# A change to a kernel

A Trainium2 kernel in raw Bass. Each change is traced through the code before it is run; then its result is given, and at the end why.

## The inputs

From the reference program:

~~~python
kernel_name = 'mk_decoder_preln_d1_seqx_r4_e17f54'
~~~

The reference program's inputs, by name, type and shape:

~~~text
x: float32 [4, 512, 512]
ctx_2048: float32 [4, 512, 512]
L0_attn_wq: float32 [512, 2048]
L0_attn_wk: float32 [512, 512]
L0_attn_wv: float32 [512, 512]
L0_attn_wo: float32 [2048, 512]
L0_ffn_Wg: float32 [512, 8]
L0_ffn_W1: float32 [8, 512, 704]
L0_ffn_W3: float32 [8, 512, 704]
L0_ffn_W2: float32 [8, 704, 512]
L0_ffn_sw1: float32 [512, 704]
L0_ffn_sw3: float32 [512, 704]
L0_ffn_sw2: float32 [704, 512]
~~~

## The kernel

This version passes the check below. Parts that the changes do not touch are left out, as marked.

~~~python
import numpy as np
import concourse.bass as bass
from concourse import mybir
from contextlib import ExitStack
NT, D, NB, TB = 16, 512, 4, 4
NG, HG, DH = 8, 4, 64
NE, CAP, HID = 8, 256, 704
EPS = 1e-5
BIG = 1e30
NU = NG * NB
NH = 4 * NU
NP, UP, NR = 17, 11, 6
NEP = NU // 2
# ... lines 14 to 19 stand in the diff
    def wait_ge(self, sem, value):
        if self.seen.get(id(sem), 0) < value:
            self.engine.wait_ge(sem, value)
            self.seen[id(sem)] = value
def slots():
    side = {}
    def plan(s, stage, b, i=0):
        side.setdefault(s, []).append((stage, b, i))
    first = ("route_turn", "cross_turn", "logits", "choose", "place", "cross_product")
    for b in range(NB):
        s = 16 * (b - 1)
        for i in range(TB):
            plan(s - 13 + i if b else s - 3 + i // 2, "stats2", b, i)
            plan(s + 1 + i, "cross_turn", b, i)
            plan(s + 2 + i, "cross_product", b, i)
            plan(s - 1 + i, "cross_round", b, i)
            plan(s + 7 + i // 2, "norm3", b, i)
            plan(s + 9 + i // 2, "route_turn", b, i)
        plan(s - (7 if b else 2), "norm2", b)
# ... lines 39 to 53 left out
def maxima():
    return [8 * (m // 3) + 3 + m % 3 for m in range(NCTX)]
def background():
    return [61 + 4 * j for j in range(NCTX)]
def decoder(nc, x_in, ctx_in, wqkv_in, wo_in, wg_in, wf_in, ident_in, mask_in, rope_in, ksin_in, rank_in, tri_in, out):
    F32, F32R, BF16 = mybir.dt.float32, mybir.dt.float32r, mybir.dt.bfloat16
    I32, U32 = mybir.dt.int32, mybir.dt.uint32
    ALU, ACT, AX = mybir.AluOpType, mybir.ActivationFunctionType, mybir.AxisListType
    with ExitStack() as root:
        scope = [root]
        def sem(name):
            return root.enter_context(nc.semaphore(name))
        def sb(name, shape, dt=F32):
            return scope[-1].enter_context(nc.sbuf_tensor(name, shape, dt))
        bank = [root.enter_context(nc.psum_tensor(f"bank{i}", [128, 512], F32)) for i in range(8)]
        X = sb("X", [128, NT, D])
        XT = [sb(f"XT{b}", [128, 2, 4, 512], F32R) for b in range(2)]
        ident = sb("ident", [128, 128])
# ... lines 72 to 75 left out
        wam = sb("wam", [128, NCTX, 4])
        wsc = sb("wsc", [128, 2, 4 * NCTX])
# ... lines 78 to 88 left out
        ql = sb("ql", [128, 2, 512], F32R)
# ... lines 90 to 134 left out
        Graw = sb("Graw", [128, 4, 8])
        rank = sb("rank", [128, 8])
        tri = sb("tri", [128, 128])
        trib = sb("trib", [128, 128], BF16)
        oneb = sb("oneb", [128, 128], BF16)
        lg = sb("lg", [128, 32])
        le = sb("le", [128, NT * 8])
        lq = sb("lq", [128, 32])
        lp = sb("lp", [128, 32])
        ohb = sb("ohb", [128, 32], BF16)
        cum = sb("cum", [128, 5, 8], BF16)
        sm = sb("sm", [128, 4, 4])
        kp = sb("kp", [128, NT])
        gk = sb("gk", [128, NT])
        gs = sb("gs", [128, NT])
        sidx = sb("sidx", [128, NT], U32)
        gidx = sb("gidx", [128, NT], U32)
        XE = XN[:, :, :].rearrange("p (z i) d -> p z i d", z=2)
# ... lines 153 to 158 stand in the diff
        d_ident, d_tab, d_wq, d_wo, d_kr, d_kt, d_k, d_zero, d_scat, d_out = (
            sem(f"d_{n}") for n in ("ident", "tab", "wq", "wo", "kr", "kt", "k", "zero", "scat", "out"))
        d_q = [sem(f"d_q{i}") for i in range(4)]
        d_ring = [sem(f"d_ring{i}") for i in range(NR)]
        d_cw = [sem(f"d_cw{i}") for i in range(3)]
        d_by = [sem(f"d_by{i}") for i in range(2)]
        d_keep = sem("d_keep")
        d_saved = sem("d_saved")
        d_again = [sem(f"d_again{i}") for i in range(3)]
        d_xe = [sem(f"d_xe{i}") for i in range(2)]
        d_oe = [sem(f"d_oe{i}") for i in range(2)]
        d_g = [sem(f"d_g{i}") for i in range(len(G))]
        p_xt, p_q, p_kv, p_vt, p_s, p_pt, p_pv, p_ao = (
            sem(f"p_{n}") for n in ("xt", "q", "kv", "vt", "s", "pt", "pv", "ao"))
        p_turn, p_prod, p_logits, p_lt, p_place, p_up, p_down = (
            sem(f"p_{n}") for n in ("turn", "prod", "logits", "lt", "place", "up", "down"))
        a_xt, a_wq, a_wo, a_kv, a_kh, a_vh, a_qh, a_exp, a_tmp, a_pt, a_o = (
            sem(f"a_{n}") for n in ("xt", "wq", "wo", "kv", "kh", "vh", "qh", "exp", "tmp", "pt", "o"))
        a_scaled, a_kept = sem("a_scaled"), sem("a_kept")
        a_turn, a_lg, a_const, a_piece, a_silu, a_h, a_oe, a_gate = (
            sem(f"a_{n}") for n in ("turn", "lg", "const", "piece", "silu", "h", "oe", "gate"))
# ... lines 180 to 190 stand in the diff
        turns = [x for x in in_order if x[0] in ("context_turn", "cross_turn", "route_turn", "expert_turn")]
        turns += [("expert_turn", m, i) for m in range(1, NE) for i in range(2)]
        turn_at = {x: n for n, x in enumerate(turns)}
        NCT = 4
        rounds = [x for x in in_order if x[0] == "cross_round"]
        begins = {at: j for j, at in enumerate(background())}
        takes = {at: m for m, at in enumerate(maxima())}
        round_at = {x: n for n, x in enumerate(rounds)}
        six = [x for x in in_order if x[0] in ("cross_product", "logits", "choose", "place")]
        six_at = {x: n for n, x in enumerate(six)}
        off = [0, 128, 384, 768]
        NX = 2 * NB
        def set_of(x):
            return 0 if x < 2 * NB - 1 else x - 6
        def bank_of(u, part):
            return bank[6 + (3 * u + part) % 2]
        def wait_part(need, u, part):
            if u < 0:
# ... lines 209 to 253 left out
        def wait_attention(need):
            need.wait_ge(p_ao, NH)
            need.wait_ge(a_o, NH // 2)
            need.wait_ge(v_x, NH)
            need.wait_ge(g_o, NH // 2)
        def wait_piece(need, m, p):
            need.wait_ge(a_piece, NP * m + p + 1)
            if p % 2:
                need.wait_ge(g_piece, 8 * m + p // 2 + 1)
# ... lines 263 to 273 left out
        def wait_wq(need, ep, part):
# ... lines 275 to 278 left out
            if part == 1:
                need.wait_ge(v_wq, ep + 1)
            else:
                need.wait_ge(g_wq, 2 * ep + part // 2 + 1)
        def wait_wo(need, ep, half):
            need.wait_ge(a_wo, 2 * ep + half + 1)
            if half == 0:
                need.wait_ge(g_wo, ep + 1)
            else:
                need.wait_ge(v_wo, ep + 1)
        def wait_wraw(need, ep):
            for part in range(3):
                wait_wq(need, ep, part)
        def wait_q(need, u):
            need.wait_ge(d_q[u % 4], 256 * (u // 4 + 1))
        def wait_xt(need, t):
            need.wait_ge(a_xt, t)
            need.wait_ge(v_xt, t)
        def wait_bank5(need, h, user):
# ... lines 298 to 312 stand in the diff
            stage, b, i = x
            if stage == "context_turn":
                if b == 0:
                    need.wait_ge(p_kv, NU - 1)
                else:
                    need.wait_ge(p_prod, 4 * b)
            elif stage == "cross_turn":
                if b == 0:
                    need.wait_ge(p_kv, NU)
                elif b == 1:
                    wait_attention(need)
                else:
                    need.wait_ge(p_down, 4 * (b - 1))
            elif stage == "route_turn":
                need.wait_ge(p_prod, b * TB + i + 1)
            elif b == 0:
                need.wait_ge(p_down, 2 * 6)
            elif b == 1:
                need.wait_ge(p_logits, NB)
# ... lines 332 to 334 left out
        def tensor_engine(e):
            need = Once(e)
            def turn_tile(src, ps):
                need.wait_ge(d_ident, 16)
                for c in range(4):
                    last = e.transpose(ps[:, tokens(c)], src[:, tokens(c)], ident[:, :])
                return last
            def first_turn(t, k):
                need.wait_ge(v_xn, t + 1)
                turn_tile(xn[xn_of(t)], bank[k]).then_inc(p_xt, 1)
# ... lines 345 to 348 left out
            def scores(h, qb):
                u, j = divmod(h, 4)
                n = 4 * h + 3 - qb
                ps = bank[n % 2]
                k = max(256, (qb + 1) * 128)
                lhs = QT[:, u % 2, j, tokens(qb)]
                wait_q(need, u)
                need.wait_ge(a_kh, u + 1)
                need.wait_ge(g_kl, u + 1)
                need.wait_ge(d_kt, 16 * (u + 1))
                if n < 2:
                    wait_xt(need, 2 * TB)
                else:
                    need.wait_ge(v_mask, n - 1)
                e.matmul(ps[:, 0:k], lhs, KT[:, u % 2, 0, 0:k], start=True, stop=False)
                e.matmul(ps[:, 0:k], lhs, KT[:, u % 2, 1, 0:k], start=False, stop=True).then_inc(p_s, 1)
            def turn_v(u):
                need.wait_ge(a_kv, u + 1)
                if u >= 2:
                    need.wait_ge(v_pt, 12 * u - 18)
                else:
                    wait_xt(need, 5)
                need.wait_ge(d_ident, 16)
# ... lines 372 to 380 stand in the diff
                else:
                    wait_xt(need, 2 * TB)
                for m, (kb, qb) in enumerate(PT_BLOCKS[part]):
                    src = P[:, h % 3, off[qb] + kb * 128:off[qb] + (kb + 1) * 128]
                    last = e.transpose(ps[:, tokens(m)], src, ident[:, :])
                last.then_inc(p_pt, 1)
            def weigh(h):
                u, j = divmod(h, 4)
                ps = bank[5]
                need.wait_ge(a_pt, 3 * h + 3)
                need.wait_ge(v_pt, 3 * h + 3)
                need.wait_ge(a_vh, u + 1)
                need.wait_ge(v_vl, u + 1)
                need.wait_ge(g_pad, 2)
                wait_bank5(need, h + 3, "weigh")
                for kb in range(4):
                    lhs = VS[:, u % 3, kb, :, :].rearrange("p a d -> p (a d)")
                    q = min(kb * 128, 256)
# ... lines 399 to 413 left out
            def attn_out(n):
# ... lines 415 to 417 left out
                ps = bank[7 if late else 5][:, :]
                wait_wo(need, ep, 0)
                need.wait_ge(a_o, 2 * u + 2)
                need.wait_ge(g_o, 2 * u + 2)
# ... lines 422 to 425 left out
                else:
                    need.wait_ge(v_x, n)
# ... lines 428 to 448 left out
            def turn(x):
# ... lines 450 to 464 left out
                elif stage == "cross_turn":
                    need.wait_ge(g_q, round_at["cross_round", b, i] + 1)
# ... lines 467 to 470 left out
                turn_tile(turned_from(x), bank[turn_bank(n)]).then_inc(p_turn, 1)
            def cross_product(b, i):
# ... lines 473 to 477 left out
                for c in range(4):
                    last = three(bank[6][:, :], yh[:, c, tokens(i)], yl[:, c, tokens(i)], CTh[:, c, :], CTl[:, c, :],
                                 c == 0, c == 3)
                last.then_inc(p_prod, 1)
            def logits(b):
# ... lines 483 to 486 left out
                need.wait_ge(g_const, 5)
                wait_bank6(("logits", b, 0))
                for c in range(4):
                    last = three(bank[6][:, :], Gh[:, c, :], Gl[:, c, :], YTh[b % 2][:, c, :], YTl[b % 2][:, c, :],
                                 c == 0, c == 3)
                last.then_inc(p_logits, 1)
            def choose(b):
                need.wait_ge(a_lg, b + 1)
                wait_bank6(("choose", b, 0))
                turn_tile(LG, bank[6]).then_inc(p_lt, 1)
            def place(b):
                need.wait_ge(v_cum, b + 1)
                need.wait_ge(a_const, 2)
                need.wait_ge(g_const, 4)
                wait_bank6(("place", b, 0))
                e.matmul(bank[6][:, 0:32], trib[:, :], ohb[:, :], start=True, stop=False)
                e.matmul(bank[6][:, 0:32], oneb[:, :], cum[:, 0:4, :].rearrange("p i e -> p (i e)"), start=False,
# ... lines 504 to 517 left out
            def ffn(x, k):
# ... lines 519 to 526 left out
                if k < 6:
                    ps = bank[CHUNK_BANK[k % 3]]
# ... lines 529 to 544 left out
                for i in range(2):
                    ps, sl = bank[2 + i][:, :], tokens(i)
# ... lines 547 to 560 left out
            for t in range(TB):
                first_turn(t, t)
            for h in range(-8, NH + 7):
# ... lines 564 to 566 left out
                    scores(h, 3)
                    scores(h, 2)
                if unit < NU:
                    for at in range(3 * k, 3 * k + 2):
                        project(unit, at // 4, at % 4)
                if 0 <= h - 3 < NH:
                    weigh(h - 3)
                if h >= NH - 11:
                    side_slot(h - NH - 15)
                if 0 <= h - 2 < NH:
                    turn_p(h - 2, 0)
                if 0 <= h < NH:
                    scores(h, 1)
                if 0 <= h - 2 < NH:
                    turn_p(h - 2, 1)
                if after_unit and k == 0:
                    turn_v(unit - 1)
                if 0 <= h < NH:
# ... lines 585 to 590 stand in the diff
                    project(unit, (3 * k + 2) // 4, (3 * k + 2) % 4)
                if 0 <= h - 7 < NH:
                    attn_out(h - 7)
                if h < -4:
                    t = h + 12
                    if t >= 6:
# ... lines 597 to 604 stand in the diff
                for k in range(8):
                    side_slot(8 * x + k - 5)
                    ffn(x, k)
            for s in range(8 * (NX - 1) - 5, max(side) + 1):
                side_slot(s)
            for m in range(NE):
                for k in range(8):
                    ffn(NX - 1 + m, k)
                    if k in (1, 2) and m + 1 < NE:
                        turn(("expert_turn", m + 1, k - 1))
            for k in range(8):
                ffn(NX - 1 + NE, k)
        def scalar_engine(e):
            need = Once(e)
            def first_turn(t, k):
                b, i = divmod(t, TB)
                need.wait_ge(p_xt, t + 1)
                if b >= 2:
                    need.wait_ge(p_kv, 13 + b)
                e.activation(XT[b % 2][:, 0, :, tokens(i)], four(bank[k][:, :]), ACT.Copy).then_inc(a_xt, 1)
# ... lines 625 to 643 left out
            def value_hi(u):
                need.wait_ge(p_vt, u + 1)
                if u >= 2:
                    need.wait_ge(v_pt, 12 * u - 15)
                if u >= 3:
                    need.wait_ge(p_pv, 4 * (u - 3) + 4)
                e.activation(VS[:, u % 3, :, 0, :], bank[4][:, 256:512].rearrange("p (i d) -> p i d", i=TB),
                             ACT.Copy).then_inc(a_vh, 1)
            def key_hi(u):
                need.wait_ge(g_k, u + 1)
# ... lines 654 to 656 left out
            def query_hi(u):
                need.wait_ge(g_rot, u + 1)
# ... lines 659 to 667 left out
            def lower_out(h):
                need.wait_ge(p_pv, h + 1)
                need.wait_ge(v_join, h)
                e.activation(Otmp[:, :], bank[5][64:128, :], ACT.Copy).then_inc(a_tmp, 1)
            def pt_hi(h, part):
# ... lines 673 to 675 left out
                e.activation(pt_part(PTh, part), bank[2 + part][:, 0:128 * n].rearrange("p (m n) -> p m n", n=128),
                             ACT.Copy).then_inc(a_pt, 1)
            def scaled(j):
# ... lines 679 to 681 left out
                for c in range(4):
                    k = wsc[:, 1, 4 * j + c:4 * j + c + 1]
                    last = e.activation(y[:, tokens(c)], y[:, tokens(c)], ACT.Copy, scale=k)
                last.then_inc(a_scaled, 1)
            def unscaled(j):
                y = xnx[:, j % 2, :]
                need.wait_ge(g_bq, j + 1)
                for c in range(4):
                    k = wsc[:, 0, 4 * j + c:4 * j + c + 1]
# ... lines 691 to 700 left out
            def turn(x):
# ... lines 702 to 704 left out
                e.activation(turned_into(x)[0], four(bank[turn_bank(n)][:, :]), ACT.Copy).then_inc(a_turn, 1)
            def logits(b):
# ... lines 707 to 711 left out
                e.activation(LG[:, :], bank[6][:, :], ACT.Copy).then_inc(a_lg, 1)
# ... lines 713 to 731 left out
            def ffn(x, k, split):
                m = set_of(x)
                if k < 6:
# ... lines 735 to 742 left out
                    e.activation(hm[0:rows, k % 2, :], bank[CHUNK_BANK[k % 3]][0:rows, 0:256],
# ... lines 744 to 751 left out
                elif k == 7:
                    if NX - 1 <= x < NX - 1 + NE:
                        for i in range(2):
                            need.wait_ge(p_down, 2 * x + i + 1)
                            if m == 1:
                                need.wait_ge(g_t2, len(rounds))
                            else:
                                need.wait_ge(d_oe[i], 16 * (m - 1))
                            e.activation(T2[i], bank[2 + i][:, :], ACT.Copy).then_inc(a_oe, 1)
# ... lines 761 to 763 left out
            for t in range(TB):
                first_turn(t, t)
# ... lines 766 to 768 left out
            for h in range(-8, NH + 7):
# ... lines 770 to 796 left out
                if after_unit and k == 1:
                    key_hi(unit - 1)
                if 0 <= h < NH:
                    exp(h, 0)
                if 0 <= h - 2 < NH:
                    pt_hi(h - 2, 2)
                if after_unit and k == 0:
                    query_hi(unit - 1)
                if 0 <= h - 3 < NH:
                    pair(h - 3)
                if h % 8 == 5 and 0 < h // 8 + 2 <= NSAVE:
                    split_wq(h // 8 + 2, 0)
                if h % 8 == 7 and 0 < h // 8 + 2 <= NSAVE:
                    split_wq(h // 8 + 2, 1)
                if h - 6 in begins:
                    unscaled(begins[h - 6])
                if h - 1 in begins:
                    scaled(begins[h - 1])
                if h < -4:
# ... lines 816 to 822 stand in the diff
            need.wait_ge(d_k, 48)
            need.wait_ge(g_const, 1)
            e.activation(Gh[:, :, 0:8], Graw[:, :, :], ACT.Copy).then_inc(a_const, 1)
            e.activation(trib[:, :], tri[:, :], ACT.Copy).then_inc(a_const, 1)
            for s in (-8, -7, -6):
                side_slot(s)
                for _ in range(min(4, len(pieces))):
                    split_piece(0, pieces.pop(0))
            for x in range(NX - 1):
                for k in range(8):
                    side_slot(8 * x + k - 5)
                    ffn(x, k, x == NX - 2)
            for s in range(8 * (NX - 1) - 5, max(side) + 1):
                side_slot(s)
            need.wait_ge(v_cum, NB)
            e.activation(le[:, :], le[:, :], ACT.Exp).then_inc(a_gate, 1)
            for m in range(NE):
                for k in range(8):
                    ffn(NX - 1 + m, k, True)
# ... lines 842 to 845 left out
        def vector_engine(e):
            need = Once(e)
            own = [0]
            def chain(instruction):
                own[0] += 1
                instruction.then_inc(v_own, 1)
            def after():
                need.wait_ge(v_own, own[0])
# ... lines 854 to 866 left out
            def stats_of(t):
                chain(e.bn_stats(st[:, t, :], X[:, t, :]))
                after()
                chain(e.bn_aggr(mv[:, t, :], st[:, t, :]))
            def normed(dst, t):
                return e.tensor_scalar(dst, X[:, t, :], mv[:, t, 0:1], rstd[:, t:t + 1], ALU.subtract, ALU.mult)
# ... lines 873 to 884 left out
            def first_turn(t, k):
                b, i = divmod(t, TB)
                need.wait_ge(a_xt, t + 1)
                if b >= 2:
                    need.wait_ge(p_kv, 13 + b)
                T = XT[b % 2]
                e.tensor_tensor(T[:, 1, :, tokens(i)], four(bank[k][:, :]), T[:, 0, :, tokens(i)].bitcast(F32),
                                ALU.subtract).then_inc(v_xt, 1)
# ... lines 893 to 906 left out
            def masked(h, qb):
# ... lines 908 to 915 left out
                e.tensor_tensor_reduce(P[:, z, off[qb]:off[qb] + k], bank[n % 2][:, 0:k], mask[:, 512 - k:512], -0.125, BIG,
                                       ALU.add, ALU.min, mn[:, z, qb:qb + 1]).then_inc(v_mask, 1)
            def rotate(u, second, fn):
# ... lines 919 to 921 left out
                if second:
                    need.wait_ge(g_rot, u)
                else:
                    need.wait_ge(a_qh, u)
                    need.wait_ge(g_ql, u)
# ... lines 927 to 929 left out
            def key_cos(u):
# ... lines 931 to 933 left out
                need.wait_ge(g_kl, u)
                e.tensor_tensor(kt1[0:64, :], bank_of(u, 2)[0:64, :], rope[0:64, 0, :], ALU.mult).then_inc(v_k1, 1)
            def value_lo(u):
# ... lines 937 to 939 left out
                e.tensor_tensor(VS[:, u % 3, :, 1, :], bank[4][:, 256:512].rearrange("p (i d) -> p i d", i=TB),
                                VS[:, u % 3, :, 0, :].bitcast(F32), ALU.subtract).then_inc(v_vl, 1)
            def join(h):
                half = slice(64 * (h % 2), 64 * (h % 2) + 64)
                need.wait_ge(a_tmp, h + 1)
                need.wait_ge(g_o, h // 2)
                e.tensor_tensor(Opair[half, :], bank[5][0:64, :], Otmp[:, :], ALU.add).then_inc(v_join, 1)
            def pt_lo(h, part):
                n = len(PT_BLOCKS[part])
                need.wait_ge(a_pt, 3 * h + part + 1)
                need.wait_ge(p_pv, h)
                e.tensor_tensor(pt_part(PTl, part), bank[2 + part][:, 0:128 * n].rearrange("p (m n) -> p m n", n=128),
                                pt_part(PTh, part).bitcast(F32), ALU.subtract).then_inc(v_pt, 1)
            def attn_out(n):
# ... lines 954 to 956 left out
                if n >= 8:
                    need.wait_ge(v_x, n - 7)
                e.tensor_tensor(X[:, t, :], X[:, t, :], bank[7 if n >= NH - 11 else 5][:, :], ALU.add).then_inc(v_x, 1)
            def scales(amax, r, d, least):
                chain(e.tensor_scalar(d, amax, least, None, ALU.max))
                after()
                chain(e.reciprocal(r, d))
                after()
                chain(e.tensor_scalar(r, r, 448.0, None, ALU.mult))
                return e.tensor_scalar(d, d, 1.0 / 448.0, None, ALU.mult)
            def rounded(n, y, r):
                q = T2[n % 2]
                chain(e.tensor_tensor(four(y), four(y), r.unsqueeze(2).to_broadcast([128, 4, 128]), ALU.mult))
                after()
                if n < 2:
                    need.wait_ge(p_kv, NU)
                else:
                    need.wait_ge(g_t2, n - 1)
                chain(e.tensor_scalar(q.bitcast(U32), y.bitcast(U32), 0x7F800000, None, ALU.bitwise_and))
                after()
                e.tensor_scalar(q, q, 2.0 ** -6, 1.5 * 2.0 ** 20, ALU.max, ALU.mult).then_inc(v_q, 1)
            def context_max(m):
# ... lines 979 to 986 stand in the diff
                need.wait_ge(a_scaled, j + 1)
                if j < 2:
                    need.wait_ge(d_zero, 16 * NT)
                else:
                    need.wait_ge(g_bq, j - 1)
                e.tensor_scalar(q.bitcast(U32), y.bitcast(U32), 0x7F800000, None, ALU.bitwise_and).then_inc(v_bm, 1)
            def large_steps_of(j):
                q = Zb[:, j % 2, :]
                need.wait_ge(v_bm, j + 1)
                e.tensor_scalar(q, q, 2.0 ** -6, 1.5 * 2.0 ** 20, ALU.max, ALU.mult).then_inc(v_bq, 1)
            def cross_round(b, i):
                t = b * TB + i
                y = T1[t % 3]
                if t < 3:
                    need.wait_ge(p_kv, NU)
                    need.wait_ge(g_ql, NU)
                else:
                    need.wait_ge(p_turn, turn_at["cross_turn", (t - 3) // TB, (t - 3) % TB] + 1)
# ... lines 1005 to 1007 left out
                if b:
                    need.wait_ge(g_q, round_at["cross_round", b - 1, i] + 1)
                chain(e.tensor_reduce(aam[:, i, :], four(y), AX.X, ALU.max, apply_absolute_value=True))
# ... lines 1011 to 1014 left out
            def turn_lo(x):
# ... lines 1016 to 1019 left out
                e.tensor_tensor(l, four(bank[turn_bank(n)][:, :]), h.bitcast(F32), ALU.subtract).then_inc(v_turn, 1)
            def cross_add(b, i):
                t = b * TB + i
                need.wait_ge(p_prod, t + 1)
                e.tensor_tensor(X[:, t, :], X[:, t, :], bank[6][:, :], ALU.add).then_inc(v_x2, 1)
# ... lines 1025 to 1035 left out
            def wide(v):
                return v.unsqueeze(2).to_broadcast([128, 4, 8])
            def choose(b):
                e3 = le[:, b * 32:b * 32 + 32].rearrange("p (i e) -> p i e", e=8)
                rk = rank[:, :].unsqueeze(1).to_broadcast([128, 4, 8])
                need.wait_ge(p_lt, b + 1)
                after()
                e.tensor_copy(l3, bank[6][:, :].rearrange("p (i n) -> p i n", i=4)[:, :, 0:8]).then_inc(v_lt, 1)
                need.wait_ge(v_lt, b + 1)
                chain(e.tensor_reduce(mx, l3, AX.X, ALU.max))
# ... lines 1046 to 1052 left out
                chain(e.tensor_reduce(em, q3, AX.X, ALU.min))
# ... lines 1054 to 1057 left out
                if b == 0:
                    need.wait_ge(g_const, 4)
# ... lines 1060 to 1065 left out
            def place(b):
# ... lines 1067 to 1070 left out
                e.tensor_tensor(p3, bank[6][:, 0:32].rearrange("p (i e) -> p i e", e=8), q3, ALU.mult).then_inc(v_place, 1)
                need.wait_ge(v_place, b + 1)
                chain(e.tensor_reduce(ps_, p3, AX.X, ALU.add))
# ... lines 1074 to 1083 left out
            def side_slot(s):
                ends = []
                for x in side.get(s, ()):
                    stage, b, i = x
                    if stage == "stats2":
                        need.wait_ge(v_x, last_x(b * TB + i) + 1)
# ... lines 1090 to 1126 left out
            def ffn(x, k, split):
                m = set_of(x)
                if k < 6:
# ... lines 1130 to 1134 left out
                    e.tensor_tensor(hm[0:rows, k % 2, :], hm[0:rows, k % 2, :], bank[CHUNK_BANK[k % 3]][up, cols],
# ... lines 1136 to 1143 left out
                elif k == 7:
                    if not NX - 1 <= x < NX - 1 + NE:
                        for i in range(2):
# ... lines 1147 to 1151 left out
                            e.tensor_tensor(X[:, t, :], X[:, t, :], bank[2 + i][:, :], ALU.add).then_inc(v_x3, 1)
# ... lines 1153 to 1155 left out
            def gates():
                e3 = le[:, :].rearrange("p (t e) -> p t e", e=8)
                need.wait_ge(a_gate, 1)
                chain(e.tensor_reduce(gs[:, :], e3, AX.X, ALU.add))
# ... lines 1160 to 1163 left out
            def combine(t):
# ... lines 1165 to 1168 left out
                e.scalar_tensor_tensor(X[:, t, :], G[k], gk[:, t:t + 1], X[:, t, :], ALU.mult, ALU.add).then_inc(v_out, 1)
# ... lines 1170 to 1173 left out
                first_norm(t)
            for t in range(TB):
                first_turn(t, t)
            split_wq_lo(0)
            for t in range(TB, 2 * TB):
                first_stats(t)
            rstd_of(slice(TB, 2 * TB))
            for t in range(TB, 2 * TB):
                first_norm(t)
            pieces = list(range(NP))
            for h in range(-8, NH + 7):
                unit, k = divmod(h + 8, 4)
                after_unit = 0 < unit <= NU
                if h == 0:
                    split_wo_lo(0)
                if 0 <= h - 1 < NH:
                    inverse_sums(h - 1)
                if h >= 0 and h % 8 == 0 and 0 < h // 8 + 1 <= NSAVE:
# ... lines 1192 to 1198 stand in the diff
                if h - 3 in begins:
                    large_steps_of(begins[h - 3])
                if 0 <= h < NH:
                    masked(h, 3)
                    masked(h, 2)
                if after_unit and k == 0:
                    key_cos(unit - 1)
                if after_unit and k == 1:
                    value_lo(unit - 1)
                if unit < NU and k == 2:
                    rotate(unit, 0, 1)
                if h >= 15 and h % 8 == 7 and h // 8 < NEP:
                    split_wo_lo(h // 8)
                if h >= NH - 11:
                    side_slot(h - NH - 15)
                if 0 <= h < NH:
                    masked(h, 1)
                if 0 <= h - 3 < NH:
                    join(h - 3)
                if 0 <= h - 2 < NH:
                    pt_lo(h - 2, 0)
                if unit < NU and k == 3:
                    rotate(unit, 1, 1)
                if 0 <= h < NH:
                    masked(h, 0)
# ... lines 1224 to 1229 stand in the diff
                    attn_out(h - 7)
                if h < -4:
                    t = h + 12
                    first_turn(t, (4, 5, 0, 1)[t - TB])
                elif h < 0:
                    first_stats(2 * h + 16)
                    first_stats(2 * h + 17)
                if h == -1:
                    rstd_of(slice(2 * TB, 4 * TB))
# ... lines 1239 to 1245 stand in the diff
            for s in (-8, -7, -6):
                side_slot(s)
                for _ in range(min(4, len(pieces))):
                    split_piece(0, pieces.pop(0))
            for x in range(NX - 1):
                for k in range(8):
                    side_slot(8 * x + k - 5)
                    ffn(x, k, x == NX - 2)
            for s in range(8 * (NX - 1) - 5, max(side) + 1):
                side_slot(s)
            gates()
            for m in range(NE):
                for k in range(8):
                    ffn(NX - 1 + m, k, True)
                    if k in (1, 2) and m + 1 < NE:
                        turn_lo(("expert_turn", m + 1, k - 1))
            todo = list(range(NT))
            after()
# ... lines 1264 to 1267 left out
        def gpsimd_engine(e):
            need = Once(e)
            def split_wq_lo(ep, part):
# ... lines 1271 to 1276 left out
                e.tensor_tensor(Wl[:, :, cols], Wraw[:, :, cols], Wh[:, :, cols].bitcast(F32),
                                ALU.subtract).then_inc(g_wq, 1)
            def split_wo_lo(ep):
                need.wait_ge(a_wo, 2 * ep + 1)
                need.wait_ge(p_ao, 8 * ep)
                e.tensor_tensor(Ol[:, 0, :], Oraw[:, 0, :], Oh[:, 0, :].bitcast(F32), ALU.subtract).then_inc(g_wo, 1)
            def normalised(h):
                z = h % 3
                need.wait_ge(v_ri, h + 1)
                for qb in range(4):
                    n = (qb + 1) * 128
                    pq = P[:, z, off[qb]:off[qb] + n]
                    e.tensor_tensor(pq, pq, ri[:, z, qb:qb + 1].to_broadcast([128, n]), ALU.mult).then_inc(g_norm, 1)
            def rotate(u):
# ... lines 1291 to 1293 left out
                e.tensor_tensor(qcs[:, 1, :], qcs[:, 1, :], q2s[:, 0, :], ALU.add).then_inc(g_rot, 1)
            def query_lo(u):
# ... lines 1296 to 1298 left out
                e.tensor_tensor(ql[:, :, :], qcs[:, :, :], qh[:, :, :].bitcast(F32), ALU.subtract).then_inc(g_ql, 1)
            def rotate_key(u):
# ... lines 1301 to 1303 left out
                e.tensor_tensor(krot[rows, :], krot[rows, :], ksin[rows, :], ALU.mult).then_inc(g_ks, 1)
                need.wait_ge(v_k1, u + 1)
                need.wait_ge(g_ks, u + 1)
                e.tensor_tensor(kt1[rows, :], kt1[rows, :], krot[rows, :], ALU.add).then_inc(g_k, 1)
            def key_lo(u):
# ... lines 1309 to 1311 left out
                e.tensor_tensor(KT[0:64, u % 2, 1, :], kt1[0:64, :], KT[0:64, u % 2, 0, :].bitcast(F32),
                                ALU.subtract).then_inc(g_kl, 1)
            def pair(h):
                u, j = divmod(h, 4)
                if j % 2:
# ... lines 1317 to 1321 left out
                    e.tensor_tensor(OTl[:, c, :], Opair[:, :], OTh[:, c, :].bitcast(F32), ALU.subtract).then_inc(g_o, 1)
            def rounded(n, y, d):
                q = T2[n % 2]
                need.wait_ge(v_q, n + 1)
                e.tensor_tensor(y, y, q, ALU.add).then_inc(g_own, 1)
                need.wait_ge(g_own, n + 1)
                e.tensor_tensor(y, y, q, ALU.subtract).then_inc(g_t2, 1)
                need.wait_ge(g_t2, n + 1)
                e.tensor_tensor(four(y), four(y), d.unsqueeze(2).to_broadcast([128, 4, 128]), ALU.mult).then_inc(g_q, 1)
# ... lines 1331 to 1338 left out
            def scatter(b):
                need.wait_ge(v_idx, b + 1)
                need.wait_ge(d_zero, 16 * NT)
                for i in range(TB):
                    e.indirect_dma_start(
                        xd, bass.IndirectOffsetOnAxis(ap=sidx[:, b * TB + i:b * TB + i + 1], axis=0), XN[:, i, :], None,
# ... lines 1345 to 1352 left out
            def split_piece(m, p):
                if p % 2:
# ... lines 1355 to 1357 left out
                    e.tensor_tensor(l, RW[:, (NP * m + p) % NR, :], h.bitcast(F32), ALU.subtract).then_inc(g_piece, 1)
# ... lines 1359 to 1365 left out
            def gather(t):
# ... lines 1367 to 1372 left out
                e.indirect_dma_start(G[k], None, oe,
                                     bass.IndirectOffsetOnAxis(ap=gidx[:, t:t + 1], axis=0)).then_inc(d_g[k], 16)
            e.memset(Zb[:, 0, :], 0.0).then_inc(g_zero, 1)
            e.memset(PTh[:, 1152:1280].bitcast(F32), 0.0).then_inc(g_pad, 1)
            e.memset(PTl[:, 1152:1280].bitcast(F32), 0.0).then_inc(g_pad, 1)
# ... lines 1378 to 1380 left out
            for h in range(-8, NH + 7):
# ... lines 1382 to 1384 left out
                    split_wo_lo(0)
                for part, at in ((0, -10), (2, -7)):
                    ep, rest = divmod(h - at, 8)
                    if rest == 0 and 0 < ep <= NSAVE:
                        split_wq_lo(ep, part)
                if h >= 15 and h % 8 == 7 and h // 8 < NEP:
                    split_wo_lo(h // 8)
                if after_unit and k == 1:
                    query_lo(unit - 1)
                if 0 <= h - 1 < NH:
                    normalised(h - 1)
                if after_unit and k == 0:
                    rotate_key(unit - 1)
                if after_unit and k == 2:
                    key_lo(unit - 1)
                if h >= NH - 11:
                    side_slot(h - NH - 15)
                if 0 <= h - 3 < NH:
# ... lines 1403 to 1412 stand in the diff
                    background_subtract(begins[h - 5])
                if h > NH + 2:
                    for _ in range(2):
                        split_piece(0, pieces.pop(0))
            wait_attention(need)
            e.memset(Gh[:, :, :].bitcast(F32), 0.0).then_inc(g_const, 1)
            e.memset(Gl[:, :, :].bitcast(F32), 0.0).then_inc(g_const, 1)
            e.memset(oneb[:, :], 1.0).then_inc(g_const, 1)
            e.memset(cum[:, 0, :], 0.0).then_inc(g_const, 1)
            need.wait_ge(a_const, 1)
            need.wait_ge(g_const, 2)
            e.tensor_tensor(Gl[:, :, 0:8], Graw[:, :, :], Gh[:, :, 0:8].bitcast(F32), ALU.subtract).then_inc(g_const, 1)
            for s in (-8, -7, -6):
                side_slot(s)
                for _ in range(min(4, len(pieces))):
                    split_piece(0, pieces.pop(0))
            for x in range(NX - 1):
                for k in range(8):
# ... lines 1431 to 1440 left out
        def sync_engine(e):
# ... lines 1442 to 1470 left out
            def turn_keys(u):
                need.wait_ge(a_kv, u + 1)
                need.wait_ge(g_k, u)
                e.dma_start(krot[0:32, :], kvs[32:64, :]).then_inc(d_kr, 16)
                e.dma_start(krot[32:64, :], kvs[0:32, :]).then_inc(d_kr, 16)
            def place_queries(u, lo):
                if lo:
                    need.wait_ge(g_ql, u + 1)
# ... lines 1479 to 1482 left out
                for j in range(HG):
                    for a in range(2):
                        row = 64 * lo + 32 * a
                        e.dma_start(QT[row:row + 32, u % 2, j, :].bitcast(F32),
                                    (ql if lo else qh)[32 * j:32 * j + 32, a, :].bitcast(F32)).then_inc(d_q[u % 4], 16)
            def double_keys(u):
                need.wait_ge(a_kh, u + 1)
                need.wait_ge(g_kl, u + 1)
# ... lines 1491 to 1495 left out
            def load_background(m):
                if 2 <= m < NCTX:
                    need.wait_ge(v_cmax, m - 1)
                elif NCTX <= m < NCTX + 2:
                    need.wait_ge(p_xt, NT)
                elif m > NCTX + 1:
                    need.wait_ge(d_keep, 16 * (m - NCTX - 1))
                else:
                    need.wait_ge(p_xt, 2 * TB)
                e.dma_start(xnx[:, m % 2, :], ctxv[m % NCTX]).then_inc(d_by[m % 2], 16)
# ... lines 1506 to 1517 left out
            def load_piece():
# ... lines 1519 to 1523 left out
                if j < NR:
                    need.wait_ge(p_kv, NU)
                    need.wait_ge(d_keep, 16 * NCTX)
# ... lines 1527 to 1536 left out
            def side_slot(s):
                for x in side.get(s, ()):
                    stage, b, i = x
                    t = b * TB + i
                    if stage == "context_turn" and t + 3 < NCTX:
# ... lines 1542 to 1544 left out
            def store(t):
# ... lines 1546 to 1549 left out
                e.dma_start(ov[t], X[:, t, :]).then_inc(d_out, 16)
            for i in range(TB):
                e.dma_start(X[:, i, :], xv[0, :, i, :]).then_inc(d_x[i], 16)
            e.dma_start(ident[:, :], ident_in).then_inc(d_ident, 16)
            load_wq(0)
            for b in range(1, NB):
                e.dma_start(X[:, b * TB:(b + 1) * TB, :], xv[b]).then_inc(d_x[TB + b], 16)
# ... lines 1557 to 1562 left out
            for h in range(-8, NH + 7):
# ... lines 1564 to 1571 left out
                    double_keys(unit - 1)
                if h % 8 == 3 and 0 < h // 8 + 2 <= NSAVE:
                    load_wq(h // 8 + 2)
                if h % 8 == 4 and 0 < h // 8 + 1 < NSAVE:
                    save_wq(h // 8 + 1)
                for part, at in ((0, -10), (1, -9), (2, -8)):
                    ep, rest = divmod(h - at, 8)
                    if rest == 0 and NSAVE < ep < NEP:
                        load_saved(ep, part)
                if h >= 0 and h % 8 == 0 and 0 < h // 8 < NEP:
                    load_wo(h // 8)
                if h >= NH - 11:
                    side_slot(h - NH - 15)
                if h == 0:
                    load_background(0)
                    load_background(1)
                if takes.get(h - 1, NCTX) < NCTX - 2:
                    load_background(takes[h - 1] + 2)
                if h - 7 in begins:
# ... lines 1591 to 1596 stand in the diff
                if h == NH - 8:
                    for t in range(3):
                        load_cw(t)
                if h == NH:
                    for _ in range(NR):
                        load_piece()
                if h > NH + 2:
                    load_piece()
                    load_piece()
                    pieces -= 2
            wait_attention(need)
            e.dma_start(Graw[:, :, :], wg_in).then_inc(d_k, 16)
            e.dma_start(rank[:, :], rank_in).then_inc(d_k, 16)
            e.dma_start(tri[:, :], tri_in).then_inc(d_k, 16)
            for s in (-8, -7, -6):
                side_slot(s)
                for _ in range(min(4, pieces)):
                    load_piece()
                    pieces -= 1
# ... lines 1616 to 1650 left out
def kernel(**inputs):
# ... lines 1652 to 1664 left out
    wq, wk, wv, wo = (a[f"L0_attn_{n}"] for n in ("wq", "wk", "wv", "wo"))
    halves = [[64 * j + 32 * a + n for j in range(4) for n in range(32)] for a in range(2)]
    wqkv = np.stack([kc(np.concatenate([wq[:, 256 * g:256 * g + 256][:, halves[0] + halves[1]], wk[:, 64 * g:64 * g + 64],
                                        wv[:, 64 * g:64 * g + 64]], axis=1)) for g in range(NG)])
    wog = np.stack([kc(wo[256 * g:256 * g + 256]) for g in range(NG)])
# ... lines 1670 to 1676 left out
    arrays = {
        "x": np.ascontiguousarray(a["x"].reshape(2048, 512)),
        "ctx": np.ascontiguousarray(a["ctx_2048"].reshape(2048, 512)),
        "wqkv": wqkv, "wo": wog,
        "wg": kc(a["L0_ffn_Wg"]), "wf": pieces,
        "ident": np.eye(128, dtype=f), "mask": mask,
# ... lines 1683 to 1687 left out
    args = [nc.dram_tensor(f"in_{k}", v.shape, mb.dt.float32, kind="ExternalInput").ap() for k, v in arrays.items()]
    o = nc.dram_tensor("out", (2048, 512), mb.dt.float32, kind="ExternalOutput").ap()
# ... lines 1690 to 1692 left out
~~~

## The check

Each version is built for the chip and then run in the instruction-level simulator with its race detector on. The run must end, and the outputs must be finite and agree with the reference within bounds. A version can fail by a data race, a semaphore race, a deadlock, NaN or inf, wrong values, a read of memory that it has not written, or a refusal by the build. The simulator fills memory that was never written with NaN and refuses most reads of bytes that still belong to an earlier tile.

## Change 1, to the kernel above

~~~diff
--- before.py
+++ after.py
@@ -14,6 +14,7 @@
 CHUNK_BANK = (4, 5, 7)
 NCTX = 16
 NSAVE = NG
+AT_PEAK = 46
 class Once:
     def __init__(self, engine):
         self.engine, self.seen = engine, {}
@@ -153,6 +154,7 @@
         xd = nc.dram_tensor("xd", (NE * CAP, D), F32).ap()
         kept = nc.dram_tensor("kept", (NCTX * 128, D), F32).ap()
         saved = nc.dram_tensor("saved", (NSAVE, 2, 128, 4, 384), F32).ap()
+        peak = nc.dram_tensor("peak", (4 * NCTX,), F32).ap()
         oe = nc.dram_tensor("oe", (NE * CAP, D), F32).ap()
         G = [XN[:, k, :] for k in range(TB)] + CW + T1
         d_x = [sem(f"d_x{i}") for i in range(TB + NB)]
@@ -180,11 +182,12 @@
         v_own, v_xn, v_xt, v_wq, v_wo, v_ri, v_mask, v_ra, v_rb, v_k1, v_vl, v_join, v_pt, v_x = (
             sem(f"v_{n}") for n in ("own", "xn", "xt", "wq", "wo", "ri", "mask", "ra", "rb", "k1", "vl", "join", "pt", "x"))
         v_bm, v_bq, g_badd, g_bq = sem("v_bm"), sem("v_bq"), sem("g_badd"), sem("g_bq")
+        p_cmax, v_peak, d_peak = sem("p_cmax"), sem("v_peak"), [sem("d_peak_out"), sem("d_peak_in")]
         v_cmax, v_cscale, v_q, v_turn, v_x2, v_xn3, v_lt, v_cum, v_place, v_idx, v_piece, v_hm, v_h, v_x3, v_out = (
             sem(f"v_{n}") for n in ("cmax", "cscale", "q", "turn", "x2", "xn3", "lt", "cum", "place", "idx", "piece",
                                     "hm", "h", "x3", "out"))
-        g_own, g_pad, g_wq, g_wo, g_norm, g_rot, g_ql, g_ks, g_k, g_kl, g_o, g_zero, g_call, g_t2, g_q, g_const, g_piece = (
-            sem(f"g_{n}") for n in ("own", "pad", "wq", "wo", "norm", "rot", "ql", "ks", "k", "kl", "o", "zero", "call", "t2", "q",
+        g_own, g_pad, g_wq, g_wo, g_norm, g_rot, g_ql, g_ks, g_k, g_kl, g_o, g_zero, g_t2, g_q, g_const, g_piece = (
+            sem(f"g_{n}") for n in ("own", "pad", "wq", "wo", "norm", "rot", "ql", "ks", "k", "kl", "o", "zero", "t2", "q",
                                     "const", "piece"))
         side = slots()
         in_order = [x for s in sorted(side) for x in side[s]]
@@ -298,15 +301,11 @@
             if user == "attn_out":
                 need.wait_ge(a_tmp, h - 2)
                 need.wait_ge(v_join, h - 2)
-            elif user == "first_turn":
-                need.wait_ge(v_x, h - 6)
             elif h == 3:
                 wait_xt(need, 6)
             elif h < 8 or h - 8 >= NH - 11:
                 need.wait_ge(a_tmp, h - 3)
                 need.wait_ge(v_join, h - 3)
-            elif 52 <= h - 1 < 60:
-                wait_xt(need, h - 44)
             else:
                 need.wait_ge(v_x, h - 7)
         def wait_turn_free(need, x):
@@ -372,9 +371,18 @@
                 for i in range(TB):
                     last = e.transpose(bank[4][:, 256 + 64 * i:320 + 64 * i], kvs[64:128, tokens(i)], ident[64:128, 64:128])
                 last.then_inc(p_vt, 1)
+            def turn_maxima():
+                need.wait_ge(v_cmax, NCTX)
+                need.wait_ge(a_pt, 3 * (AT_PEAK - 2))
+                need.wait_ge(v_pt, 3 * (AT_PEAK - 2))
+                e.transpose(bank[4][0:64, 256:384], wam[:, :, :].rearrange("p i c -> p (i c)"), ident[:, :]).then_inc(p_cmax, 1)
             def turn_p(h, part):
                 ps = bank[2 + part]
                 need.wait_ge(g_norm, 4 * h + 4)
+                if part == 0 and 51 <= h < 59:
+                    wait_xt(need, h - 42)
+                if part == 2 and h == AT_PEAK - 1:
+                    need.wait_ge(v_peak, 1)
                 if h:
                     need.wait_ge(a_pt, 3 * (h - 1) + part + 1)
                     need.wait_ge(v_pt, 3 * (h - 1) + part + 1)
@@ -585,6 +593,8 @@
                     scores(h, 0)
                 if after_unit and k == 1:
                     need.wait_ge(v_vl, unit)
+                if h == AT_PEAK:
+                    turn_maxima()
                 if 0 <= h - 2 < NH:
                     turn_p(h - 2, 2)
                 if unit < NU:
@@ -597,8 +607,9 @@
                         wait_xt(need, t - 5)
                     first_turn(t, (4, 5, 0, 1)[t - TB])
                 if 52 <= h < 60:
-                    wait_bank5(need, h, "first_turn")
-                    first_turn(h - 44, 5)
+                    need.wait_ge(a_pt, 3 * (h - 2) + 1)
+                    need.wait_ge(v_pt, 3 * (h - 2) + 1)
+                    first_turn(h - 44, 2)
             for s in (-8, -7, -6):
                 side_slot(s)
             for x in range(NX - 1):
@@ -816,7 +827,7 @@
                     t = h + 12
                     first_turn(t, (4, 5, 0, 1)[t - TB])
                 if 52 <= h < 60:
-                    first_turn(h - 44, 5)
+                    first_turn(h - 44, 2)
                 if h > NH + 2:
                     for _ in range(2):
                         split_piece(0, pieces.pop(0))
@@ -979,8 +990,11 @@
                 need.wait_ge(d_by[m % 2], 16 * (m // 2 + 1))
                 e.tensor_reduce(wam[:, m, :], four(xnx[:, m % 2, :]), AX.X, ALU.max,
                                 apply_absolute_value=True).then_inc(v_cmax, 1)
+            def context_peak():
+                need.wait_ge(p_cmax, 1)
+                e.tensor_reduce(wsc[0:64, 1, 0:1], bank[4][0:64, 256:384], AX.X, ALU.max).then_inc(v_peak, 1)
             def context_scales():
-                need.wait_ge(g_call, 1)
+                need.wait_ge(d_peak[1], 16)
                 scales(wsc[:, 0, :], wsc[:, 1, :], wsc[:, 0, :], 1e-6).then_inc(v_cscale, 1)
             def steps_of(j):
                 y, q = xnx[:, j % 2, :], Zb[:, j % 2, :]
@@ -1192,7 +1206,7 @@
                     split_wq_lo(h // 8 + 1)
                 if h in takes:
                     context_max(takes[h])
-                if h == 49:
+                if h == AT_PEAK + 5:
                     context_scales()
                 if h - 2 in begins:
                     steps_of(begins[h - 2])
@@ -1224,6 +1238,8 @@
                 if 0 <= h - 2 < NH:
                     pt_lo(h - 2, 1)
                     pt_lo(h - 2, 2)
+                if h == AT_PEAK:
+                    context_peak()
                 if unit < NU and k in (1, 2):
                     rotate(unit, k - 1, 0)
                 if 0 <= h - 7 < NH:
@@ -1239,7 +1255,7 @@
                 if 51 <= h < 59:
                     first_norm(h - 43)
                 if 52 <= h < 60:
-                    first_turn(h - 44, 5)
+                    first_turn(h - 44, 2)
                 if h > NH + 2:
                     for _ in range(2):
                         split_piece(0, pieces.pop(0))
@@ -1403,10 +1419,6 @@
                     pair(h - 3)
                 if unit < NU and k == 3:
                     rotate(unit)
-                if h == 45:
-                    need.wait_ge(v_cmax, NCTX)
-                    e.partition_all_reduce(wsc[:, 0, :], wam[:, :, :].rearrange("p i c -> p (i c)"), 128,
-                                           bass.bass_isa.ReduceOp.max).then_inc(g_call, 1)
                 if h - 4 in begins:
                     background_add(begins[h - 4])
                 if h - 5 in begins:
@@ -1591,6 +1603,12 @@
                     keep(begins[h - 7])
                 if h in begins:
                     load_background(NCTX + begins[h])
+                if h == AT_PEAK + 2:
+                    need.wait_ge(v_peak, 1)
+                    e.dma_start(peak.unsqueeze(1), wsc[0:64, 1, 0:1]).then_inc(d_peak[0], 16)
+                if h == AT_PEAK + 3:
+                    need.wait_ge(d_peak[0], 16)
+                    e.dma_start(wsc[:, 0, :], peak.partition_broadcast(128)).then_inc(d_peak[1], 16)
                 if 8 <= h < 24:
                     need.wait_ge(g_zero, 1)
                     e.dma_start(xdz[h - 8], Zb[:, 0, :]).then_inc(d_zero, 16)
~~~

### Trace

1. The diff, hunk by hunk.
 - `AT_PEAK = 46`, a loop number.
 - DRAM tensor `peak`, 64 F32.
 - Semaphores: `p_cmax`, `v_peak`, `d_peak[0..1]` added; `g_call` removed.
 - `wait_bank5` loses its "first_turn" user and the `wait_xt(need, h - 44)` branch.
 - `turn_maxima` on TensorE transposes `wam` into `bank[4][0:64, 256:384]`.
 - `turn_p` gains waits: part 0 for heads 51..58, part 2 for head 45.
 - `first_turn(h - 44, ...)` for loops 52..59 moves from bank 5 to bank 2 on three engines.
 - `context_peak` on VectorE reduces bank 4 into `wsc[0:64, 1, 0:1]`; `context_scales` waits `d_peak[1]` and moves from loop 49 to 51.
 - The Pool `partition_all_reduce` is removed.
 - Two sync DMAs at loops 48 and 49: `wsc` to `peak`, then `peak` to `wsc[:, 0, :]`.

2. Value flow of the maximum. `wam` is [128, 16, 4], flattened as 4*i + c, 64 columns. The transpose gives [64, 128]; the maximum along the free axis is the maximum over the 128 partitions for each of the 64 pairs. `wam` already holds absolute maxima. `peak.unsqueeze(1)` is [64, 1], so element 4*i + c lands at that DRAM index, and `partition_broadcast(128)` returns it as column 4*i + c on every partition. The readers use `4 * j + c`. This is the same result that the all-reduce left in `wsc[:, 0, :]`, so values agree.

3. Are all 16 maxima written before the transpose? `maxima()` gives 8*(15//3)+3 = 43 for m = 15, so VectorE runs the last `context_max` at loop 43. `need.wait_ge(v_cmax, NCTX)` on TensorE at loop 46 needs count 16, met from loop 43 work alone. The identity was loaded and waited for long before.

4. Does the transpose collide in bank 4? Three kinds of access come before it.
 - `turn_p(43, 2)`, read by `pt_hi` and `pt_lo`: the waits are for 3*44 = 132 on `a_pt` and `v_pt`, which is part 2 of head 43 done on both engines.
 - `turn_v(12)`, issued at loop 44 (unit 13, k 0) into columns 256:512: at loop 45 TensorE runs `need.wait_ge(v_vl, unit)` with 13, so `value_lo(12)` has finished, and it subtracts the value that `value_hi(12)` wrote.
 - TensorE's own writes, which land in issue order by the Trainium skill's PSUM page.
 The bank is therefore quiet when the transpose begins.

5. What follows in bank 4? At loop 46 `turn_p(44, 2)` is issued after `turn_maxima`. Part 2 is the remaining two of ten 128-wide blocks if the other parts fill whole banks, columns 0:256; the table is left out, but `turn_v` already shares columns 256:512 with it. `context_peak` reads after `pt_lo(44, 2)` on VectorE, and `pt_lo(44, 2)` waits `a_pt` 135, so ScalarE's read of that bank is over. Could TensorE write during the reduce? The next TensorE write is `turn_p(45, 2)` at loop 47, which has `need.wait_ge(v_peak, 1)`. `turn_v(13)` at loop 48 comes later on the same queue. ScalarE next reads the bank only after `turn_p(45, 2)`. The PSUM page's rule that two engines may not touch one bank and quadrant together is kept.

6. A transpose also clears `has_written` bits in its bank. The printed bank 4 users at this time are transposes, read out before reuse; no accumulation is open there.

7. Does this wait for itself? TensorE loop 46 needs `pt_lo(43, 2)` from VectorE loop 45. VectorE loop 46 needs `p_cmax` and `turn_p(44, 2)`, both TensorE loop 46. TensorE loop 47 needs `v_peak` from VectorE loop 46. Each need points backwards; no cycle.

8. The `wsc` trip. `context_peak` writes `wsc[0:64, 1, 0:1]` and increments `v_peak`. Sync at loop 48 waits `v_peak` 1, stores with `d_peak[0]` += 16; at loop 49 it waits 16 before loading, with `d_peak[1]` += 16. The Trainium skill's DMA page says a dependent DMA needs the full completion count, and 16 is that. VectorE at loop 51 waits `d_peak[1]` 16 before `scales`. `scales` then overwrites `wsc[:, 1, :]` as `r`: the store that read column 0 there is finished, since the load was issued after it. Each of the semaphores is raised once, so no count can be met by another DMA. The store reads only 64 written partitions, and the load fills all 128 of `wsc[:, 0, :]` before the first read.

9. Could sync be held at loop 48 or 49 by something that VectorE does after loop 51? The added waits need VectorE loop 46 only. `context_scales` precedes the first `scaled`, at loop 62 (61 + 1), so the later loop is early enough. Some sync waits in this range are left out, but they are unchanged.

10. Bank 2 in place of bank 5, first trip, loop 52. `turn_p(50, 0)` wrote bank 2 earlier in the loop. TensorE then waits `a_pt` and `v_pt` for 3*50+1 = 151, exactly part 0 of head 50 read by both. `first_turn(8, 2)` writes; ScalarE reads it; VectorE waits `a_xt` 9 and reads it. At loop 53 `turn_p(51, 0)` runs `wait_xt(need, 9)`, both readers done. Middle, loop 56: tile 12, `wait_xt` 13 by head 55 at loop 57. Last, loop 59: tile 15; head 58 at loop 60 waits 16. The range 51..58 covers all eight.

11. Does the bank 2 wait hang? ScalarE and VectorE do `pt_hi(h-2, 0)` and `pt_lo(h-2, 0)` before their own `first_turn` in the same loop; the `p_kv` needs are 15 at loop 52 (units 0..14 are projected by loop 51) and 16 at loop 56. `first_norm(8)` runs at VectorE loop 51, before `v_xn` 9 is wanted. No cycle.

12. What did bank 5 lose? For `weigh` at loops 53..60 the branch falls to `need.wait_ge(v_x, h - 7)`. At loop 53 that is 46, so `attn_out(45)` from loop 52 has been added to X and bank 5 is free. `attn_out` still waits `a_tmp` and `v_join` for h - 2. With no tile transpose between them, these cover bank 5.

13. The Pool removal drops a wait on `v_cmax` there. Background tiles are reloaded at loop 61 after `p_xt` 16; tile 15's transpose needed VectorE work after loop 43, so the reloads are ordered behind the maxima reads.

14. Build legality. VectorE may read PSUM and write SBUF; the transpose is fp32 with an fp32 PSUM output; DMA touches only SBUF and DRAM. Three more semaphores leave the declared total near 140 of the 256 on the core, of which some are reserved. No printed use of `g_call` remains.

15. The riskiest new access is the VectorE reduce of bank 4 between TensorE writes, closed by `need.wait_ge(v_peak, 1)` before `turn_p(45, 2)`. The second is bank 2's reuse, closed by `wait_xt(need, h - 42)`. Nothing found remains open, so the forecast is a pass, with a small remainder for the one-column DRAM store and unseen lines.

Verdict before the run: it passes the check (chance of passing: 88 in 100).

### Result

The version passed the check. It also gave the right result on a Trainium2 chip.

## Why change 1 passed

A near version failed with a data race:

~~~text
PsumBankConflict: PSUM bank conflict (core 0): Activation READ(bank4) and the earlier PE WRITE(bank4) both use PSUM bank 4, partitions 0-31, and nothing orders them: the earlier instruction is PE instruction #1989 and engine Activation is only synchronized with PE instructions through #1988.
Prior Instruction I-2705 :  PE Matmult wait:S[v_cmax]>=16 out=[dt.float32@bank4_set+256:[[512, 64], [1, 128]]] in=[dt.float32@ident_set:[[128, 128], [1, 128]], dt.float32@wam_set:[[64, 128], [1, 64]]] start_tensor_calc=True stop_tensor_calc=True is_transpose=True tile_size=(128, 64) tile_position=(0, 0)  update:S[p_cmax]++1
[cut]
~~~

From that version to this one:

~~~diff
--- before.py
+++ after.py
@@ -368,6 +368,4 @@
                 else:
                     wait_xt(need, 5)
-                if 4 * u - 4 > AT_PEAK:
-                    need.wait_ge(v_peak, 1)
                 need.wait_ge(d_ident, 16)
                 for i in range(TB):
@@ -376,4 +374,6 @@
             def turn_maxima():
                 need.wait_ge(v_cmax, NCTX)
+                need.wait_ge(a_pt, 3 * (AT_PEAK - 2))
+                need.wait_ge(v_pt, 3 * (AT_PEAK - 2))
                 e.transpose(bank[4][0:64, 256:384], wam[:, :, :].rearrange("p i c -> p (i c)"), ident[:, :]).then_inc(p_cmax, 1)
             def turn_p(h, part):
@@ -382,4 +382,6 @@
                 if part == 0 and 51 <= h < 59:
                     wait_xt(need, h - 42)
+                if part == 2 and h == AT_PEAK - 1:
+                    need.wait_ge(v_peak, 1)
                 if h:
                     need.wait_ge(a_pt, 3 * (h - 1) + part + 1)
@@ -592,8 +594,8 @@
                 if after_unit and k == 1:
                     need.wait_ge(v_vl, unit)
+                if h == AT_PEAK:
+                    turn_maxima()
                 if 0 <= h - 2 < NH:
                     turn_p(h - 2, 2)
-                if h == AT_PEAK:
-                    turn_maxima()
                 if unit < NU:
                     project(unit, (3 * k + 2) // 4, (3 * k + 2) % 4)
@@ -1205,6 +1207,4 @@
                 if h in takes:
                     context_max(takes[h])
-                if h == AT_PEAK + 1:
-                    context_peak()
                 if h == AT_PEAK + 5:
                     context_scales()
@@ -1239,4 +1239,6 @@
                     pt_lo(h - 2, 1)
                     pt_lo(h - 2, 2)
+                if h == AT_PEAK:
+                    context_peak()
                 if unit < NU and k in (1, 2):
                     rotate(unit, k - 1, 0)
~~~

The riskiest place is bank 4 at loop 46. The transpose there shares the bank with `turn_p(43, 2)` before it and `turn_p(44, 2)` after it. `need.wait_ge(a_pt, 3 * (AT_PEAK - 2))` and its `v_pt` twin ask for 132, so both readers of head 43's part 2 are done. `turn_maxima()` stands ahead of `turn_p(h - 2, 2)`, so ScalarE's next read, `pt_hi(44, 2)`, whose waits are left out but which must follow `turn_p(44, 2)`, comes after the transpose.

The near version issued the transpose after `turn_p(44, 2)` and waited for neither reader of head 44's part 2. Its message names PE write #1989, updating `p_cmax`, against an Activation read ordered only through #1988. That read is likely `pt_hi(44, 2)` and #1988 likely the last transpose of `turn_p(44, 2)`.

`context_peak` now follows `pt_lo(44, 2)`, which waits `a_pt` 135. `turn_p(45, 2)` then waits `v_peak` 1, which also covers the later `turn_v(13)` on the same queue. The near version had no such wait in `turn_p(45, 2)`, but its reduce was ordered all the same: `context_peak` stood ahead of `masked(47, 3)` on VectorE, and `scores(47, 1)`, issued before `turn_p(45, 2)`, waits `v_mask` 189.

The deciding rule is in the message and on the Trainium skill's PSUM page: two engines on one bank and quadrant must be ordered, even at disjoint columns.

The trace in hindsight. The forecast was right. Steps 4 and 5 decided it: 132 closes bank 4 before the transpose, 135 and `v_peak` close it afterwards. Recounted: last maximum at loop 43; `turn_v(12)` at loop 44 and `turn_v(13)` at 48; 151 for head 50; `wait_xt` 9, 13 and 16 at loops 53, 57 and 60; `v_x` 46 at loop 53; 141 semaphores, if `CW` and `T1` hold three each.

Step 4 took the order of `value_hi(12)` before `value_lo(12)` partly from left-out waits. Step 5 guessed part 2's columns 0:256 from an unprinted table. Step 9 left unseen sync waits open. The passing run settles these for the simulator, and the correct run on the chip supports the one-column DRAM store doubted in step 15.

To carry over. When a new TensorE write borrows columns of a PSUM bank that already rotates between producers and readers, check that every engine's reads of the previous contents are waited for before it. Check too that the next write to that bank waits for the new reader, whatever columns each uses.
